# A change to a kernel

A Trainium2 kernel in raw Bass. Each change is traced through the code before it is run; then its result is given, and at the end why.

## The inputs

The reference program's inputs, by name, type and shape:

~~~text
x: float32 [8192, 128]
adj: int32 [8192, 8192]
L1_gnn_W: float32 [128, 128]
L1_gnn_a: float32 [256, 1]
L2_gnn_W: float32 [128, 128]
L2_gnn_a: float32 [256, 1]
L3_gnn_W: float32 [128, 128]
L3_gnn_a: float32 [256]
~~~

## The kernel

This version passes the check below. Parts that the changes do not touch are left out, as marked.

~~~python
from contextlib import ExitStack
import concourse.bass as bass
from concourse import mybir
F32 = mybir.dt.float32
BF16 = mybir.dt.bfloat16
FP8 = mybir.dt.float8e4
I32 = mybir.dt.int32
U32 = mybir.dt.uint32
U8 = mybir.dt.uint8
ALU = mybir.AluOpType
ACT = mybir.ActivationFunctionType
AXX = mybir.AxisListType.X
P = 128
N = 8192
F = 128
T = N // P
HALF = N // 2
SEG = 128
NSEG = N // SEG
SLOTS = 64
GROUPS = 4
PER = SLOTS // GROUPS
CI = 512
NC = N // CI
TC = CI // P
TRB = 8
HT = HALF // P // TRB
BIG = 3.0e38
EPS = 1e-5
THR = 1e-4
QJ = T // 4
WR = 4
def hold(eng, sem, value):
    eng.wait_ge(sem, value)
    if not isinstance(value, int):
        eng.sem_inc(SPARE[0], 1)
SPARE = []
SEMS = []
class Phase:
    def __init__(self, nc):
        self.nc, self.all = nc, []
    def __enter__(self):
        SEMS[:] = [self.take]
        return self
    def take(self, name):
        self.all.append(self.nc.alloc_semaphore(name=name))
        return self.all[-1]
    def __exit__(self, *_):
        self.nc.all_engine_barrier()
        self.nc.clear_and_free_semaphores(self.all)
        self.nc.all_engine_barrier()
class Steps:
    def __init__(self, eng, sem, base=0):
        self.eng, self.sem, self.base, self.n = eng, sem, base, 0
    def did(self, ins):
        self.n += 1
        ins.then_inc(self.sem, 1)
    def settle(self):
        self.eng.wait_ge(self.sem, self.base + self.n)
    def do(self, ins):
        self.did(ins)
        self.settle()
class Tally:
    def __init__(self, eng, sem, start=0):
        self.eng, self.sem, self.n = eng, sem, 0
        self.reg = eng.alloc_register(f"tally_{sem.name}")
        eng.reg_mov(self.reg, start)
    def wait(self, n=1):
        self.eng.reg_add(self.reg, self.reg, n)
        hold(self.eng, self.sem, self.reg)
    def did(self, ins):
        self.n += 1
        ins.then_inc(self.sem, 1)
    def settle(self):
        n, self.n = self.n, 0
        self.wait(n)
    def do(self, ins):
        self.did(ins)
        self.settle()
def neighbour_max(nc, x, adj, mask_t, nm, deg, consts):
    ident_b, iota_b, segbase, = consts
    with ExitStack() as ctx:
        sb = lambda n, s, d: ctx.enter_context(nc.sbuf_tensor(n, s, d))
        sem = SEMS[0]
        adjb = sb("adjb", [P, 2, HALF], I32)
        maskb = sb("maskb", [P, 2, HALF], BF16)
        localb = sb("localb", [P, 2, HALF], BF16)
        stage = sb("stage", [P, T, CI], FP8)
        ring = sb("ring", [P, GROUPS, PER * F], F32)
        top = sb("top", [P, NSEG, 8], F32)
        keys = sb("keys", [P, NSEG * 8], F32)
        srt = sb("srt", [P, SLOTS], F32)
        pad = sb("pad", [P, SLOTS], F32)
        junk = sb("junk", [P, SLOTS], F32)
        idx = sb("idx", [P, 2, SLOTS], U32)
        part = sb("part", [P, GROUPS, F], F32)
        found = sb("found", [P, T], F32)
        degh = sb("degh", [P, T, 2], F32)
        miss = sb("miss", [P, T], F32)
        missed = sb("missed", [P, 1], F32)
        missed_all = sb("missed_all", [P, 1], F32)
        flag = sb("flag", [P, 1], I32)
        tp = [ctx.enter_context(nc.psum_tensor(f"tp{i}", [P, TRB, P], BF16)) for i in range(4)]
        adj_in = [sem("adj_in0"), sem("adj_in1")]
        mask_ready = sem("mask_ready")
        local_made = sem("local_made")
        transposed = sem("transposed")
        evacuated = sem("evacuated")
        stage_out = sem("stage_out")
        dve_step = sem("dve_step")
        idx_ready = sem("idx_ready")
        gathered = [sem(f"gathered{g}") for g in range(GROUPS)]
        ring_used = sem("ring_used")
        missed_ready = sem("missed_ready")
# ... lines 115 to 119 left out
        fb_step = sem("fb_step")
        nm_done = sem("nm_done")
        block = ctx.enter_context(nc.Block())
        x_rows = x
        lim = ring[:, :, :].rearrange("p g n -> p (g n)")
        FJ = 64
        xb = stage[:, :, :].rearrange("p a b -> p (a b)").bitcast(F32)
        tmp = adjb[:, :, :].rearrange("p h n -> p (h n)").bitcast(F32)
        @block.sync
        def _(sp):
            for h in range(2):
                sp.dma_start(adjb[:, h, :], adj[0:P, h * HALF:(h + 1) * HALF]).then_inc(adj_in[h], 16)
            with sp.Fori(1, T) as t:
                for h in range(2):
                    hold(sp, mask_ready, t * 2 - 1 + h)
                    sp.dma_start(adjb[:, h, :], adj[bass.ds(t * P, P), h * HALF:(h + 1) * HALF]).then_inc(adj_in[h], 16)
            sp.wait_ge(flag_ready, 1)
            more = sp.value_load(flag[0:1, 0:1], min_val=0, max_val=1)
            with sp.If(more != 0):
                with sp.Fori(0, T) as t:
                    hold(sp, fb_adj_used, t + 1)
                    sp.dma_start(adjb[:, :, :].rearrange("p h n -> p (h n)"), adj[bass.ds(t * P, P), :]).then_inc(fb_adj, 16)
                    with sp.Fori(0, N // FJ) as s:
                        hold(sp, fb_step, (t * (N // FJ) + s) * 3 + 1)
                        sp.dma_start(
                            xb[:, :].rearrange("p n -> p n"),
                            x_rows[bass.ds(s * FJ, FJ), :].rearrange("j f -> (j f)").partition_broadcast(P),
                        ).then_inc(fb_x, 16)
        @block.gpsimd
        def _(pool):
            with pool.Fori(0, T // 2) as it:
                for k in range(2):
                    hold(pool, idx_ready, it * 2 + k + 1)
                    for g in range(GROUPS):
                        hold(pool, ring_used, (it * 2 + k) * GROUPS + g + 1)
                        for s in range(PER):
                            pool.indirect_dma_start(
                                ring[:, g, s * F:(s + 1) * F], None, x_rows,
                                bass.IndirectOffsetOnAxis(ap=idx[:, k, g * PER + s:g * PER + s + 1], axis=0),
                            ).then_inc(gathered[g], 16)
            pool.wait_ge(missed_ready, 1)
            nc.gpsimd.partition_all_reduce(missed_all[:, :], missed[:, :], P, bass.bass_isa.ReduceOp.max).then_inc(missed_shared, 1)
        @block.scalar
        def _(act):
            act.sem_inc(evacuated, 4)
            act.sem_inc(stage_out, 16)
            with act.Fori(0, T // TC) as it:
                for k in range(TC):
                    t = it * TC + k
                    for h in range(2):
                        hold(act, adj_in[h], (t + 1) * 16)
                        hold(act, local_made, t * 2 + h + 1)
                        hold(act, transposed, t * 8 + (h + 1) * HT)
                        nc.scalar.activation(maskb[:, h, :], adjb[:, h, :], ACT.Sign,
                                             accum_out=degh[:, bass.ds(t, 1), h]).then_inc(mask_ready, 1)
                    if k == 0:
                        hold(act, stage_out, (it + 1) * 16)
                    for b in range(2 * HT):
                        hold(act, transposed, t * 8 + 8 + b + 1)
                        nc.scalar.activation(stage[:, b * TRB:(b + 1) * TRB, k * P:(k + 1) * P],
                                             tp[b % 4][:, :, :], ACT.Copy, saturate=False).then_inc(evacuated, 1)
                hold(act, evacuated, 4 + (it + 1) * 8 * TC)
                act.dma_start(mask_t[bass.ds(it, 1), :, :].rearrange("c p n -> p (c n)"),
                              stage[:, :, :].rearrange("p a b -> p (a b)").bitcast(U8)).then_inc(stage_out, 16)
            act.wait_ge(stage_out, (NC + 1) * 16)
        @block.tensor
        def _(pe):
            pe.sem_inc(transposed, 8)
            with pe.Fori(0, T) as t:
                for h in range(2):
                    pe.wait_ge(mask_ready, t * 2 + h + 1)
                    for b in range(HT):
                        pe.wait_ge(evacuated, t * 8 + h * HT + b + 1)
                        for i in range(TRB):
                            j = (b * TRB + i) * P
                            last = nc.tensor.transpose(tp[(h * HT + b) % 4][:, i, :], maskb[:, h, j:j + P], ident_b[:, :])
                        last.then_inc(transposed, 1)
        @block.vector
        def _(dve):
            dve.sem_inc(local_made, 2)
            dve.sem_inc(ring_used, GROUPS)
            steps = Tally(dve, dve_step)
            def extract(t, k):
                for h in range(2):
                    hold(dve, mask_ready, t * 2 + h + 1)
                    nc.vector.tensor_tensor(
                        out=localb[:, h, :].rearrange("p (s c) -> p s c", c=SEG),
                        in0=maskb[:, h, :].rearrange("p (s c) -> p s c", c=SEG),
                        in1=iota_b[:, :].unsqueeze(1).to_broadcast([P, NSEG // 2, SEG]),
                        op=ALU.mult).then_inc(local_made, 1)
                for h in range(2):
                    hold(dve, local_made, t * 2 + h + 3)
                    for s in range(NSEG // 2):
                        last = nc.vector.max(out=top[:, h * (NSEG // 2) + s, :], in_=localb[:, h, s * SEG:(s + 1) * SEG])
                steps.do(last)
                flat = top[:, :, :].rearrange("p s e -> p (s e)")
                steps.do(nc.vector.scalar_tensor_tensor(out=keys[:, :], in0=flat, scalar=0.0, in1=segbase[:, :], op0=ALU.is_gt, op1=ALU.mult))
                steps.do(nc.vector.tensor_tensor(out=keys[:, :], in0=keys[:, :], in1=flat, op=ALU.add))
                for r in range(SLOTS // 8):
                    steps.do(nc.vector.max(out=srt[:, 8 * r:8 * r + 8], in_=keys[:, :]))
                    steps.do(nc.vector.match_replace(out=keys[:, :], in_to_replace=srt[:, 8 * r:8 * r + 8], in_values=keys[:, :], imm_value=0.0))
                steps.did(nc.vector.tensor_scalar(junk[:, :], srt[:, :], 0.0, 0.0, ALU.is_gt, ALU.add, accum_out=found[:, bass.ds(t, 1)]))
                steps.do(nc.vector.tensor_scalar(pad[:, :], srt[:, :], 0.0, srt[:, 0:1], ALU.is_equal, ALU.mult))
                steps.do(nc.vector.tensor_tensor(out=pad[:, :], in0=pad[:, :], in1=srt[:, :], op=ALU.max))
                steps.did(nc.vector.tensor_scalar(idx[:, k % 2, :], pad[:, :], -1.0, 0.0, ALU.add, ALU.max))
                steps.settle()
                dve.sem_inc(idx_ready, 1)
            def reduce(t):
                for g in range(GROUPS):
                    hold(dve, gathered[g], (t + 1) * 16 * PER)
                    nc.vector.tensor_reduce(part[:, g, :], ring[:, g, :].rearrange("p (k f) -> p f k", f=F), axis=AXX,
                                            op=ALU.max).then_inc(ring_used, 1)
                hold(dve, ring_used, (t + 2) * GROUPS)
                nc.vector.tensor_reduce(nm[:, bass.ds(t, 1), :].rearrange("p o f -> p (o f)"), part[:, :, :].rearrange("p g f -> p f g"), axis=AXX,
                                        op=ALU.max).then_inc(dve_step, 1)
                steps.n += 1
                steps.settle()
            extract(0, 0)
            with dve.Fori(0, T // 2 - 1) as it:
                for k in range(2):
                    extract_at = it * 2 + k + 1
                    extract(extract_at, k + 1)
                    reduce(it * 2 + k)
            extract(T - 1, T - 1)
            reduce(T - 2)
            reduce(T - 1)
            steps.settle()
            dve.wait_ge(mask_ready, 2 * T)
            steps.do(nc.vector.tensor_tensor(out=deg[:, :], in0=degh[:, :, 0], in1=degh[:, :, 1], op=ALU.add))
            steps.do(nc.vector.tensor_tensor(out=miss[:, :], in0=deg[:, :], in1=found[:, :], op=ALU.not_equal))
            nc.vector.tensor_reduce(missed[:, :], miss[:, :], axis=AXX, op=ALU.max).then_inc(missed_ready, 1)
            dve.wait_ge(missed_shared, 1)
            nc.vector.tensor_copy(flag[:, :], missed_all[:, :]).then_inc(flag_ready, 1)
            dve.wait_ge(flag_ready, 1)
            dve.wait_ge(stage_out, (NC + 1) * 16)
            more = dve.value_load(flag[0:1, 0:1], min_val=0, max_val=1)
            with dve.If(more != 0):
# ... lines 257 to 259 left out
                with dve.Fori(0, T) as t:
                    hold(dve, fb_adj, (t + 1) * 16)
                    nc.vector.tensor_scalar(lim, adjb[:, :, :].rearrange("p h n -> p (h n)"), 0.0, 2.0, ALU.not_equal, ALU.mult).then_inc(nm_done, 1)
                    hold(dve, nm_done, t * 3 + 1)
                    nc.vector.tensor_scalar(lim, lim, -1.0, BIG, ALU.add, ALU.mult).then_inc(nm_done, 1)
                    nc.vector.memset(part[:, 0, :], -BIG).then_inc(nm_done, 1)
                    hold(dve, nm_done, t * 3 + 3)
                    with dve.Fori(0, chunks) as s:
# ... lines 268 to 272 left out
                        hold(dve, fb_step, n + 1)
                        nc.vector.tensor_reduce(part[:, 1, :], tmp.rearrange("p (j f) -> p f j", f=F), axis=AXX, op=ALU.max).then_inc(fb_step, 1)
                        hold(dve, fb_step, n + 2)
                        nc.vector.tensor_tensor(out=part[:, 0, :], in0=part[:, 0, :], in1=part[:, 1, :], op=ALU.max).then_inc(fb_step, 1)
                        hold(dve, fb_step, n + 3)
                    nc.vector.tensor_copy(nm[:, bass.ds(t, 1), :].rearrange("p o f -> p (o f)"), part[:, 0, :]).then_inc(fb_adj_used, 1)
                    hold(dve, fb_adj_used, t + 2)
def first_norm(nc, x, X, deg, has, stats):
    with ExitStack() as ctx:
        sem = SEMS[0]
        bn = ctx.enter_context(nc.sbuf_tensor("bn0", [P, T, 6], F32))
        xin = ctx.enter_context(nc.sbuf_tensor("xin", [P, T, F], F32))
        x_in, step, bn_done, ag_done = sem("x_in"), sem("step0"), sem("bn_done"), sem("ag_done")
        block = ctx.enter_context(nc.Block())
        @block.sync
        def _(sp):
            sp.dma_start(xin[:, :, :], x.rearrange("(t p) f -> p t f", p=P)).then_inc(x_in, 16)
        @block.vector
        def _(dve):
            s = Steps(dve, step)
            s.do(nc.vector.tensor_scalar(has[:, :], deg[:, :], 1.0, None, ALU.min))
            s.do(nc.vector.tensor_tensor(out=X[:, :, :], in0=X[:, :, :], in1=has[:, :].unsqueeze(2).to_broadcast([P, T, F]), op=ALU.mult))
            dve.wait_ge(x_in, 16)
            s.do(nc.vector.tensor_tensor(out=X[:, :, :], in0=X[:, :, :], in1=xin[:, :, :], op=ALU.add))
            for t in range(T):
                nc.vector.bn_stats(bn[:, t, :], X[:, t, :]).then_inc(bn_done, 1)
            dve.wait_ge(bn_done, T)
            for t in range(T):
                nc.vector.bn_aggr(stats[:, t, :], bn[:, t, :]).then_inc(ag_done, 1)
            dve.wait_ge(ag_done, T)
# ... lines 303 to 305 left out
    s.do(nc.vector.tensor_tensor(out=X[:, :, :], in0=X[:, :, :], in1=stats[:, :, 0].unsqueeze(2).to_broadcast([P, T, F]), op=ALU.subtract))
    dve.wait_ge(sqrt_done, 1)
    s.do(nc.vector.reciprocal(rstd[:, :], rstd[:, :]))
    s.do(nc.vector.tensor_tensor(out=X[:, :, :], in0=X[:, :, :], in1=rstd[:, :].unsqueeze(2).to_broadcast([P, T, F]), op=ALU.mult))
def attention_layer(nc, layer, W, a_src, a_dst, mask_t, X, has, stats, rstd, ident, lastrow, nhd, dest):
    cut = layer == 1
    with ExitStack() as ctx:
        sb = lambda n, s, d: ctx.enter_context(nc.sbuf_tensor(f"{n}_{layer}", s, d))
        names = [0]
        def sem(n):
            names[0] += 1
            return SEMS[0](f"{n}_{layer}")
        XT = sb("XT", [P, N], F32)
        GX = sb("GX", [P, T, F], F32)
        Wn = sb("Wn", [P, F], F32)
        WT = sb("WT", [P, F], F32)
# ... lines 322 to 327 left out
        D = sb("D", [P, 1], F32)
        nb = sb("nb", [P, 3], F32)
        E = sb("E", [P, T], F32)
        G = sb("G", [P, T], F32)
# ... lines 332 to 336 left out
        banks = [ctx.enter_context(nc.psum_tensor(f"bank{i}_{layer}", [P, 512], F32)) for i in range(8)]
        with ExitStack() as pctx:
            psem = lambda n: SEMS[0](f"{n}_{layer}")
            if cut:
                B = pctx.enter_context(nc.sbuf_tensor("B_1", [P, T], F32))
                rest = pctx.enter_context(nc.sbuf_tensor("rest_1", [P, T], F32))
# ... lines 343 to 349 left out
            NG = T // 4
            @block.sync
            def _(sp):
                sp.dma_start(Wn[:, :], W).then_inc(w_in, 16)
                sp.dma_start(A3[:, 0:1], a_src).then_inc(w_in, 16)
                sp.dma_start(A3[:, 1:2], a_dst).then_inc(w_in, 16)
            @block.gpsimd
            def _(pool):
                pool.wait_ge(dm_sb, 1)
                nc.gpsimd.partition_all_reduce(D[:, :], dm[:, :], P, bass.bass_isa.ReduceOp.max).then_inc(d_all, 1)
            @block.tensor
            def _(pe):
                pe.wait_ge(w_in, 48)
                nc.tensor.transpose(banks[4][:, 0:P], Wn[:, :], ident[:, :]).then_inc(wt_ps, 1)
                pe.wait_ge(wt_sb, 2)
                nc.tensor.matmul(banks[5][:, 0:3], WT[:, :], A3[:, :], start=True, stop=True).then_inc(u_ps, 1)
                if not cut:
                    pe.wait_ge(cm_sb, 1)
                    nc.tensor.matmul(banks[7][:, 0:F], cm[:, :], Wn[:, :], start=True, stop=True).then_inc(wa_ps, 1)
                pe.wait_ge(x_ready, 1)
                for g in range(NG):
                    if g >= 4:
                        pe.wait_ge(ev, g - 3)
                    for k in range(4):
                        last = nc.tensor.transpose(banks[g % 4][:, k * P:(k + 1) * P], X[:, 4 * g + k, :], ident[:, :])
                    last.then_inc(tr, 1)
                pe.wait_ge(u_sb, 2)
                pe.wait_ge(ev, NG)
                for t in range(T):
                    last = nc.tensor.matmul(banks[6][:, 3 * t:3 * t + 3], XT[:, t * P:(t + 1) * P], U3[:, :], start=True, stop=True)
                last.then_inc(sd_ps, 1)
                if not cut:
                    pe.wait_ge(mean_sb, 1)
                    nc.tensor.matmul(banks[4][0:1, 0:F], zc[:, :], Wn[:, :], start=True, stop=True).then_inc(mean_ps, 1)
            @block.scalar
            def _(act):
                act.wait_ge(act_sqrt, 1)
                nc.scalar.activation(rstd[:, :], rstd[:, :], ACT.Sqrt).then_inc(sqrt_done, 1)
                for g in range(NG):
                    act.wait_ge(tr, g + 1)
                    nc.scalar.activation(XT[:, g * CI:(g + 1) * CI], banks[g % 4][:, :], ACT.Copy).then_inc(ev, 1)
                act.wait_ge(nb_sb, 1)
                nc.scalar.activation(E[:, :], sdh[:, :, 1], ACT.Exp, bias=nb[:, 0:1], scale=0.8).then_inc(egb, 1)
                nc.scalar.activation(G[:, :], sdh[:, :, 1], ACT.Exp, bias=nb[:, 1:2], scale=0.2).then_inc(egb, 1)
                if cut:
                    nc.scalar.activation(B[:, :], sdh[:, :, 1], ACT.Exp, bias=nb[:, 2:3]).then_inc(egb, 1)
# ... lines 396 to 443 left out
                    s.do(nc.vector.tensor_scalar(dest["kg"][:, :, 3:6], dest["km"][:, :, 3:6], -1.0, None, ALU.mult))
                    s.do(nc.vector.tensor_copy(dest["km"][:, :, 6], v))
# ... lines 446 to 478 left out
        PO = CI // 2
        made = [0]
        def chunks(eng, chunk, end, say_last=False):
            chunk(0, 0, True)
            with eng.Fori(0, NC // 2 - 1) as it:
                chunk(it * 2 + 1, 1, False)
                chunk(it * 2 + 2, 0, False)
            if say_last:
                chunk(NC - 1, 1, False, True)
            else:
                chunk(NC - 1, 1, False)
            end(NC - 1, 1)
        @block.sync
        def _(sp):
            def load(c, b, k):
                src = mask_t[bass.ds(c, 1), :, :].rearrange("c p (t n) -> p (c t) n", n=CI)
                sp.dma_start(m[:, b, k * QJ:(k + 1) * QJ, :].bitcast(U8), src[:, k * QJ:(k + 1) * QJ, :]).then_inc(mask_in[b][k], 16)
            for b in range(2):
                for k in range(4):
                    load(b, b, k)
            with sp.Fori(0, NC // 2 - 1) as it:
                for b in range(2):
                    for k in range(4):
                        hold(sp, w_made, (it * 2 + b) * T + (k + 1) * QJ)
                        load(it * 2 + b + 2, b, k)
        if not cut:
            @block.gpsimd
            def _(pool):
                def load(c, b):
                    pool.dma_start(nhc[0:1, b, :], nhd[:, bass.ds(c * CI, CI)]).then_inc(nh_in[b], 16)
                for b in range(2):
                    load(b, b)
                with pool.Fori(0, NC // 2 - 1) as it:
                    for b in range(2):
                        hold(pool, post_ps, it * 2 + b + 1)
                        load(it * 2 + b + 2, b)
        @block.tensor
        def _(pe):
            def row_terms(c):
                if cut:
                    pe.wait_ge(rep_used, c + 1)
                nc.tensor.matmul(banks[7][:, :], Urep[:, :], XT[:, bass.ds(c * CI, CI)], start=True, stop=True).then_inc(z_ps, 1)
            def post(c, b):
                if not cut:
                    pe.wait_ge(nh_in[b], (c - b + 2) * 8)
                pe.wait_ge(num_ready, c + 1)
                pe.wait_ge(post_used, c + 1)
                for k in range(TC):
                    out = hb[k // 2]
                    o = (k % 2) * PO
                    lhs = num[:, k * P:(k + 1) * P]
                    if cut:
                        last = nc.tensor.matmul(out[:, o:o + F], lhs, Wn[:, :], start=True, stop=True)
                    else:
                        nc.tensor.matmul(out[:, o:o + F + 1], lhs, Wa[:, :], start=True, stop=False)
                        last = nc.tensor.matmul(out[:, o:o + F + 1], nhc[0:1, b, k * P:(k + 1) * P], mrow[0:1, :], start=False, stop=True)
                last.then_inc(post_ps, 1)
            def chunk(c, b, first, last_chunk=False):
                if first:
                    row_terms(0)
                if cut:
                    for j in range(T):
                        if j == 24 and not first:
                            post(c - 1, 1 - b)
                        g_in_order.wait()
                        nc.tensor.matmul(banks[4][0:8, :], dest["kg"][:, j, :], u[:, j % 4, :], start=(j == 0), stop=False)
                        nc.tensor.matmul(banks[4][0:8, :], dest["km"][:, j, :], m[:, b, j, :], start=False, stop=(j == T - 1)).then_inc(g_used, 1)
                    pe.wait_ge(den_sb, c + 1)
                    pe.wait_ge(z_made, c + 1)
                    for k in range(3):
                        last = nc.tensor.matmul(banks[5 + k][:, :], dest["sel"][0:8, k, :], den7[:, :], start=True, stop=True)
                    last.then_inc(rep_ps, 1)
                for j in range(T):
                    if j == 8 and not first and not cut:
                        post(c - 1, 1 - b)
                    if j == 32 and not last_chunk:
                        row_terms(c + 1)
                    w_in_order.wait()
                    last = nc.tensor.matmul(acc[b][:, :], GX[:, j, :], w[:, j % WR, :], start=(j == 0), stop=(j == T - 1))
                    last.then_inc(w_used, 1)
            w_in_order = Tally(pe, w_made)
            g_in_order = Tally(pe, g_made) if cut else None
            chunks(pe, chunk, post, True)
        @block.scalar
        def _(act):
            def take(c, b):
                hold(act, w_used, WR + (c + 1) * T)
                hold(act, num_used, c + 1)
                if not cut:
                    nc.scalar.activation(num[:, :], acc[b][:, :], ACT.Copy).then_inc(num_ready, 1)
            def expo(c):
                hold(act, mn_done, c + 1)
                nc.scalar.activation(ex[:, :, :], ex[:, :, :], ACT.Exp).then_inc(ex_done, 1)
            def chunk(c, b, first):
                hold(act, q_used, c + 1)
                hold(act, z_ps, c + 1)
                nc.scalar.activation(z[:, b, :], banks[7][:, :], ACT.Relu, bias=D[:, 0:1]).then_inc(z_made, 1)
                hold(act, z_made, c + 1)
                nc.scalar.activation(qb[:, b, :], z[:, b, :], ACT.Exp, scale=-0.8).then_inc(q_ready, 1)
                if cut:
                    if not first:
                        expo(c - 1)
                    hold(act, g_used, 4 + (c + 1) * T)
                    nc.scalar.activation(den7[:, :], banks[4][0:8, :], ACT.Copy).then_inc(den_sb, 1)
                    hold(act, chain, c * 8 + 3)
                    nc.scalar.activation(theta[:, :], den[:, :], ACT.Ln, scale=THR).then_inc(ln_done, 1)
                    hold(act, chain, c * 8 + 8)
                    nc.scalar.activation(theta[:, :], theta[:, :], ACT.Exp).then_inc(th_done, 1)
                elif not first:
                    take(c - 1, 1 - b)
                    expo(c - 1)
            def end(c, b):
                if not cut:
                    take(c, b)
                expo(c)
            chunks(act, chunk, end)
# ... lines 595 to 671 left out
                    def keep(j):
                        nc.vector.scalar_tensor_tensor(out=u[:, j % 4, :], in0=theta[:, :], scalar=E[:, j:j + 1], in1=m[:, b, j, :],
                                                       op0=ALU.is_le, op1=ALU.mult).then_inc(u_made, 1)
# ... lines 675 to 693 left out
            def wait_of(c, b):
                return (c - b + 2) * 8
# ... lines 696 to 699 left out
            chunks(dve, chunk, end)
def program(nc, x, adj, W1, a1, W2, a2, W3, a3, out):
    mask_t = nc.dram_tensor("mask_t", [NC, P, T * CI], U8, kind="Internal").ap()
    nhd = nc.dram_tensor("nhd", [1, N], F32, kind="Internal").ap()
    with ExitStack() as ctx:
        SPARE[:] = [ctx.enter_context(nc.semaphore("spare"))]
        sb = lambda n, s, d: ctx.enter_context(nc.sbuf_tensor(n, s, d))
        X = sb("X", [P, T, F], F32)
        ident = sb("ident", [P, P], F32)
        lastrow = sb("lastrow", [P, P], F32)
        deg = sb("deg", [P, T], F32)
        has = sb("has", [P, T], F32)
        nohas = sb("nohas", [P, T], F32)
        nhT = sb("nhT", [T, P], F32)
        stats = sb("stats", [P, T, 2], F32)
        rstd = sb("rstd", [P, T], F32)
        kg = sb("kg", [P, T, 8], BF16)
        km = sb("km", [P, T, 8], BF16)
        sel = sb("sel", [8, 3, P], F32)
        with Phase(nc), ExitStack() as c0:
            sb0 = lambda n, s, d: c0.enter_context(nc.sbuf_tensor(n, s, d))
            ident_b = sb0("ident_b", [P, P], BF16)
            iota_i = sb0("iota_i", [P, NSEG * 8], I32)
            iota_b = sb0("iota_b", [P, SEG], BF16)
            segbase = sb0("segbase", [P, NSEG * 8], F32)
            with ExitStack() as c1:
                made, used, again = (SEMS[0](n) for n in ("made", "used", "again"))
                block = c1.enter_context(nc.Block())
                @block.gpsimd
                def _(pool):
                    s = Steps(pool, made)
                    s.do(nc.gpsimd.memset(ident[:, :], 0.0))
                    s.do(nc.gpsimd.affine_select(out=ident[:, :], in_=ident[:, :], compare_op=ALU.not_equal, fill=1.0, base=0, pattern=[[-1, P]], channel_multiplier=1))
                    s.do(nc.gpsimd.memset(lastrow[:, :], 0.0))
                    s.do(nc.gpsimd.affine_select(out=lastrow[:, :], in_=lastrow[:, :], compare_op=ALU.not_equal, fill=1.0, base=-(P - 1), pattern=[[0, P]], channel_multiplier=1))
                    s.do(nc.gpsimd.iota(iota_i[:, 0:SEG], pattern=[[1, SEG]], base=1, channel_multiplier=0))
                    pool.wait_ge(used, 2)
                    s.do(nc.gpsimd.iota(iota_i[:, :], pattern=[[SEG, NSEG], [0, 8]], base=0, channel_multiplier=0))
                    s.do(nc.gpsimd.memset(sel[:, :, :], 1.0))
                    for k in range(3):
                        s.do(nc.gpsimd.affine_select(out=sel[:, k, :], in_=sel[:, k, :], compare_op=ALU.is_ge, fill=0.0, base=-3 * k, pattern=[[0, P]], channel_multiplier=1))
                        hi = (2, 5, 6)[k]
                        s.do(nc.gpsimd.affine_select(out=sel[:, k, :], in_=sel[:, k, :], compare_op=ALU.is_ge, fill=0.0, base=hi, pattern=[[0, P]], channel_multiplier=-1))
                @block.vector
                def _(dve):
                    dve.wait_ge(made, 5)
                    nc.vector.tensor_copy(ident_b[:, :], ident[:, :]).then_inc(used, 1)
                    nc.vector.tensor_copy(iota_b[:, :], iota_i[:, 0:SEG]).then_inc(used, 1)
                    dve.wait_ge(made, 6)
                    nc.vector.tensor_copy(segbase[:, :], iota_i[:, :]).then_inc(again, 1)
                    dve.wait_ge(again, 1)
            neighbour_max(nc, x, adj, mask_t, X, deg, (ident_b, iota_b, segbase))
            first_norm(nc, x, X, deg, has, stats)
        with Phase(nc), ExitStack() as c2:
            tps = c2.enter_context(nc.psum_tensor("tps", [T, P], F32))
# ... lines 755 to 757 left out
            def _(dve):
                nc.vector.tensor_scalar(nohas[:, :], has[:, :], -1.0, 1.0, ALU.mult, ALU.add).then_inc(a, 1)
                dve.wait_ge(b, 1)
                nc.vector.tensor_copy(nhT[:, :], tps[:, :]).then_inc(c, 1)
            @block.tensor
            def _(pe):
                pe.wait_ge(a, 1)
                nc.tensor.transpose(tps[:, :], nohas[:, :], ident[:, :]).then_inc(b, 1)
            @block.sync
            def _(sp):
                sp.wait_ge(c, 1)
                sp.dma_start(nhd.rearrange("o (t p) -> (o t) p", p=P), nhT[:, :]).then_inc(d, 16)
                sp.wait_ge(d, 16)
        dest = {"kg": kg, "km": km, "sel": sel}
        with Phase(nc):
            attention_layer(nc, 1, W1, a1[0:F, :], a1[F:2 * F, :], mask_t, X, has, stats, rstd, ident, lastrow, nhd, dest)
        with Phase(nc):
# ... lines 775 to 781 left out
            def _(dve):
                normalise(nc, dve, want, got, Steps(dve, step), X, stats, rstd)
                dve.sem_inc(ready, 1)
            @block.scalar
            def _(act):
                act.wait_ge(want, 1)
                nc.scalar.activation(rstd[:, :], rstd[:, :], ACT.Sqrt).then_inc(got, 1)
            @block.sync
            def _(sp):
                sp.wait_ge(ready, 1)
                sp.dma_start(out.rearrange("(t p) f -> p t f", p=P), X[:, :, :]).then_inc(done, 16)
                sp.wait_ge(done, 16)
_INS = ["x", "adj", "L1_gnn_W", "L1_gnn_a", "L2_gnn_W", "L2_gnn_a", "L3_gnn_W", "L3_gnn_a"]
def kernel(**inputs):
# ... lines 796 to 800 left out
    for name in _INS:
# ... lines 802 to 805 left out
        args.append(nc.dram_tensor(f"in_{name}", a.shape, mybir.dt.from_np(a.dtype), kind="ExternalInput").ap())
    out = nc.dram_tensor("out", (N, F), F32, kind="ExternalOutput").ap()
# ... lines 808 to 811 left out
~~~

## The check

Each version is built for the chip and then run in the instruction-level simulator with its race detector on. The run must end, and the outputs must be finite and agree with the reference within bounds. A version can fail by a data race, a semaphore race, a deadlock, NaN or inf, wrong values, a read of memory that it has not written, or a refusal by the build. The simulator fills memory that was never written with NaN and refuses most reads of bytes that still belong to an earlier tile.

## Change 1, to the kernel above

~~~diff
--- before.py
+++ after.py
@@ -17,7 +17,7 @@
 HALF = N // 2
 SEG = 128
 NSEG = N // SEG
-SLOTS = 64
+SLOTS = 40
 GROUPS = 4
 PER = SLOTS // GROUPS
 CI = 512
@@ -77,36 +77,56 @@
     def do(self, ins):
         self.did(ins)
         self.settle()
-def neighbour_max(nc, x, adj, mask_t, nm, deg, consts):
-    ident_b, iota_b, segbase, = consts
+def neighbour_max(nc, x, adj, mask_t, x_ext, nm, deg, consts):
+    ident_b, iota_b, segbase = consts
     with ExitStack() as ctx:
         sb = lambda n, s, d: ctx.enter_context(nc.sbuf_tensor(n, s, d))
         sem = SEMS[0]
         adjb = sb("adjb", [P, 2, HALF], I32)
         maskb = sb("maskb", [P, 2, HALF], BF16)
-        localb = sb("localb", [P, 2, HALF], BF16)
+        localb = sb("localb", [P, HALF], BF16)
         stage = sb("stage", [P, T, CI], FP8)
         ring = sb("ring", [P, GROUPS, PER * F], F32)
-        top = sb("top", [P, NSEG, 8], F32)
-        keys = sb("keys", [P, NSEG * 8], F32)
+        xs = sb("xs", [P, 3, T, F], BF16)
+        top = sb("top", [P, NSEG, 8], BF16)
+        keys = sb("keys", [P, NSEG, 8], F32)
         srt = sb("srt", [P, SLOTS], F32)
         pad = sb("pad", [P, SLOTS], F32)
-        junk = sb("junk", [P, SLOTS], F32)
+        junk = sb("junk", [P, T], F32)
         idx = sb("idx", [P, 2, SLOTS], U32)
-        part = sb("part", [P, GROUPS, F], F32)
+        part = sb("part", [P, GROUPS + NSEG // 8, F], F32)
+        pen = sb("pen", [P, 2, T], BF16)
+        pen_t = sb("pen_t", [T, 2, P], BF16)
+        counts = sb("counts", [P, T], F32)
+        several = sb("several", [P, T], F32)
         found = sb("found", [P, T], F32)
-        degh = sb("degh", [P, T, 2], F32)
-        miss = sb("miss", [P, T], F32)
+        due = sb("due", [P, T], F32)
         missed = sb("missed", [P, 1], F32)
         missed_all = sb("missed_all", [P, 1], F32)
         flag = sb("flag", [P, 1], I32)
-        tp = [ctx.enter_context(nc.psum_tensor(f"tp{i}", [P, TRB, P], BF16)) for i in range(4)]
+        ones = sb("ones", [P, 1], BF16)
+        tp = [ctx.enter_context(nc.psum_tensor(f"tp{i}", [P, TRB, P], BF16)) for i in range(2)]
+        cnt = ctx.enter_context(nc.psum_tensor("cnt", [P, T], F32))
+        pen_ps = ctx.enter_context(nc.psum_tensor("pen_ps", [T, P], BF16))
+        sums = [ctx.enter_context(nc.psum_tensor(f"sums{i}", [P, 8, F], F32)) for i in range(2)]
+        x_in = sem("x_in")
+        x_copied = sem("x_copied")
+        split = sem("split")
+        low_ready = sem("low_ready")
+        low_in = sem("low_in")
         adj_in = [sem("adj_in0"), sem("adj_in1")]
         mask_ready = sem("mask_ready")
         local_made = sem("local_made")
         transposed = sem("transposed")
         evacuated = sem("evacuated")
         stage_out = sem("stage_out")
+        counted = sem("counted")
+        cnt_used = sem("cnt_used")
+        pen_ready = sem("pen_ready")
+        pen_turned = sem("pen_turned")
+        pen_in = sem("pen_in")
+        sums_ready = sem("sums_ready")
+        sums_used = sem("sums_used")
         dve_step = sem("dve_step")
         idx_ready = sem("idx_ready")
         gathered = [sem(f"gathered{g}") for g in range(GROUPS)]
@@ -120,13 +140,13 @@
         fb_step = sem("fb_step")
         nm_done = sem("nm_done")
         block = ctx.enter_context(nc.Block())
-        x_rows = x
-        lim = ring[:, :, :].rearrange("p g n -> p (g n)")
+        lim = xs[:, :, :, :].rearrange("p k t f -> p (k t f)").bitcast(F32)[:, 0:N]
         FJ = 64
         xb = stage[:, :, :].rearrange("p a b -> p (a b)").bitcast(F32)
         tmp = adjb[:, :, :].rearrange("p h n -> p (h n)").bitcast(F32)
         @block.sync
         def _(sp):
+            sp.dma_start(nm[:, :, :], x.rearrange("(t p) f -> p t f", p=P)).then_inc(x_in, 16)
             for h in range(2):
                 sp.dma_start(adjb[:, h, :], adj[0:P, h * HALF:(h + 1) * HALF]).then_inc(adj_in[h], 16)
             with sp.Fori(1, T) as t:
@@ -142,11 +162,15 @@
                     with sp.Fori(0, N // FJ) as s:
                         hold(sp, fb_step, (t * (N // FJ) + s) * 3 + 1)
                         sp.dma_start(
-                            xb[:, :].rearrange("p n -> p n"),
-                            x_rows[bass.ds(s * FJ, FJ), :].rearrange("j f -> (j f)").partition_broadcast(P),
+                            xb, x[bass.ds(s * FJ, FJ), :].rearrange("j f -> (j f)").partition_broadcast(P),
                         ).then_inc(fb_x, 16)
         @block.gpsimd
         def _(pool):
+            pool.dma_start(x_ext[0:N, :], x).then_inc(x_copied, 16)
+            pool.wait_ge(low_ready, 1)
+            pool.dma_start(x_ext[N:N + 1, :], part[0:1, 0, :]).then_inc(low_in, 16)
+            pool.wait_ge(x_copied, 16)
+            pool.wait_ge(low_in, 16)
             with pool.Fori(0, T // 2) as it:
                 for k in range(2):
                     hold(pool, idx_ready, it * 2 + k + 1)
@@ -154,100 +178,157 @@
                         hold(pool, ring_used, (it * 2 + k) * GROUPS + g + 1)
                         for s in range(PER):
                             pool.indirect_dma_start(
-                                ring[:, g, s * F:(s + 1) * F], None, x_rows,
+                                ring[:, g, s * F:(s + 1) * F], None, x_ext,
                                 bass.IndirectOffsetOnAxis(ap=idx[:, k, g * PER + s:g * PER + s + 1], axis=0),
                             ).then_inc(gathered[g], 16)
             pool.wait_ge(missed_ready, 1)
             nc.gpsimd.partition_all_reduce(missed_all[:, :], missed[:, :], P, bass.bass_isa.ReduceOp.max).then_inc(missed_shared, 1)
         @block.scalar
         def _(act):
-            act.sem_inc(evacuated, 4)
+            act.sem_inc(evacuated, 2)
             act.sem_inc(stage_out, 16)
-            with act.Fori(0, T // TC) as it:
+            def turn_in(t, k):
+                hold(act, pen_turned, t + 1)
+                nc.scalar.activation(pen_t[:, k % 2, :], pen_ps[:, :], ACT.Copy).then_inc(pen_in, 1)
+            def stages(it, first):
                 for k in range(TC):
                     t = it * TC + k
                     for h in range(2):
                         hold(act, adj_in[h], (t + 1) * 16)
                         hold(act, local_made, t * 2 + h + 1)
                         hold(act, transposed, t * 8 + (h + 1) * HT)
-                        nc.scalar.activation(maskb[:, h, :], adjb[:, h, :], ACT.Sign,
-                                             accum_out=degh[:, bass.ds(t, 1), h]).then_inc(mask_ready, 1)
+                        nc.scalar.activation(maskb[:, h, :], adjb[:, h, :], ACT.Sign).then_inc(mask_ready, 1)
                     if k == 0:
                         hold(act, stage_out, (it + 1) * 16)
                     for b in range(2 * HT):
                         hold(act, transposed, t * 8 + 8 + b + 1)
                         nc.scalar.activation(stage[:, b * TRB:(b + 1) * TRB, k * P:(k + 1) * P],
-                                             tp[b % 4][:, :, :], ACT.Copy, saturate=False).then_inc(evacuated, 1)
-                hold(act, evacuated, 4 + (it + 1) * 8 * TC)
+                                             tp[b % 2][:, :, :], ACT.Copy, saturate=False).then_inc(evacuated, 1)
+                    if k or not first:
+                        turn_in(t - 1, k - 1)
+                hold(act, evacuated, 2 + (it + 1) * 8 * TC)
                 act.dma_start(mask_t[bass.ds(it, 1), :, :].rearrange("c p n -> p (c n)"),
                               stage[:, :, :].rearrange("p a b -> p (a b)").bitcast(U8)).then_inc(stage_out, 16)
+            stages(0, True)
+            with act.Fori(1, T // TC) as it:
+                stages(it, False)
+            turn_in(T - 1, T - 1)
             act.wait_ge(stage_out, (NC + 1) * 16)
         @block.tensor
         def _(pe):
             pe.sem_inc(transposed, 8)
-            with pe.Fori(0, T) as t:
-                for h in range(2):
-                    pe.wait_ge(mask_ready, t * 2 + h + 1)
-                    for b in range(HT):
-                        pe.wait_ge(evacuated, t * 8 + h * HT + b + 1)
-                        for i in range(TRB):
-                            j = (b * TRB + i) * P
-                            last = nc.tensor.transpose(tp[(h * HT + b) % 4][:, i, :], maskb[:, h, j:j + P], ident_b[:, :])
-                        last.then_inc(transposed, 1)
+            pe.wait_ge(split, 5)
+            def sum_groups(t, k):
+                hold(pe, pen_ready, t + 1)
+                nc.tensor.transpose(pen_ps[:, :], pen[:, k % 2, :], ident_b[:, :]).then_inc(pen_turned, 1)
+                pe.wait_ge(pen_in, t + 1)
+                for e in range(NSEG // 8):
+                    pe.wait_ge(sums_used, t * (NSEG // 8) + e + 1)
+                    for half in range(2):
+                        g0 = 8 * e + 4 * half
+                        nc.tensor.matmul(sums[e % 2][:, 4 * half:4 * half + 4, :].rearrange("p g f -> p (g f)"), pen_t[:, k % 2, :],
+                                         ident_b[0:T, g0:g0 + 4].unsqueeze(2).to_broadcast([T, 4, F]), start=True, stop=False, skip_group_check=True)
+                        for g in range(4):
+                            for part_ in range(3):
+                                last = nc.tensor.matmul(sums[e % 2][:, 4 * half + g, :], stage[:, g0 + g, k * P:(k + 1) * P], xs[:, part_, g0 + g, :],
+                                                        start=False, stop=(part_ == 2), skip_group_check=True)
+                    last.then_inc(sums_ready, 1)
+            def tiles(it, first):
+                for k in range(TC):
+                    t = it * TC + k
+                    for h in range(2):
+                        pe.wait_ge(mask_ready, t * 2 + h + 1)
+                        for b in range(HT):
+                            pe.wait_ge(evacuated, t * 8 + h * HT + b + 1)
+                            for i in range(TRB):
+                                j = (b * TRB + i) * P
+                                last = nc.tensor.transpose(tp[(h * HT + b) % 2][:, i, :], maskb[:, h, j:j + P], ident_b[:, :])
+                            last.then_inc(transposed, 1)
+                    hold(pe, evacuated, t * 8 + 8 + 2)
+                    hold(pe, cnt_used, t + 1)
+                    for g in range(T):
+                        last = nc.tensor.matmul(cnt[:, g:g + 1], stage[:, g, k * P:(k + 1) * P], ones[:, :], start=True, stop=True)
+                    last.then_inc(counted, 1)
+                    if k or not first:
+                        sum_groups(t - 1, (k - 1) % TC)
+            tiles(0, True)
+            with pe.Fori(1, T // TC) as it:
+                tiles(it, False)
+            sum_groups(T - 1, TC - 1)
         @block.vector
         def _(dve):
             dve.sem_inc(local_made, 2)
             dve.sem_inc(ring_used, GROUPS)
+            dve.sem_inc(sums_used, 2)
+            dve.sem_inc(cnt_used, 1)
             steps = Tally(dve, dve_step)
+            nc.vector.memset(part[0:1, 0, :], -BIG).then_inc(low_ready, 1)
+            steps.do(nc.vector.memset(ones[:, :], 1.0))
+            dve.wait_ge(x_in, 16)
+            for k in range(3):
+                nc.vector.tensor_copy(xs[:, k, :, :], nm[:, :, :]).then_inc(split, 1)
+                dve.wait_ge(split, 2 * k + 1)
+                if k < 2:
+                    nc.vector.tensor_tensor(out=nm[:, :, :], in0=nm[:, :, :], in1=xs[:, k, :, :], op=ALU.subtract).then_inc(split, 1)
+                    dve.wait_ge(split, 2 * k + 2)
+            dve.wait_ge(low_in, 16)
             def extract(t, k):
                 for h in range(2):
                     hold(dve, mask_ready, t * 2 + h + 1)
                     nc.vector.tensor_tensor(
-                        out=localb[:, h, :].rearrange("p (s c) -> p s c", c=SEG),
+                        out=localb[:, :].rearrange("p (s c) -> p s c", c=SEG),
                         in0=maskb[:, h, :].rearrange("p (s c) -> p s c", c=SEG),
                         in1=iota_b[:, :].unsqueeze(1).to_broadcast([P, NSEG // 2, SEG]),
                         op=ALU.mult).then_inc(local_made, 1)
-                for h in range(2):
                     hold(dve, local_made, t * 2 + h + 3)
                     for s in range(NSEG // 2):
-                        last = nc.vector.max(out=top[:, h * (NSEG // 2) + s, :], in_=localb[:, h, s * SEG:(s + 1) * SEG])
-                steps.do(last)
-                flat = top[:, :, :].rearrange("p s e -> p (s e)")
-                steps.do(nc.vector.scalar_tensor_tensor(out=keys[:, :], in0=flat, scalar=0.0, in1=segbase[:, :], op0=ALU.is_gt, op1=ALU.mult))
-                steps.do(nc.vector.tensor_tensor(out=keys[:, :], in0=keys[:, :], in1=flat, op=ALU.add))
+                        last = nc.vector.max(out=top[:, h * (NSEG // 2) + s, :], in_=localb[:, s * SEG:(s + 1) * SEG])
+                    steps.do(last)
+                hold(dve, counted, t + 1)
+                nc.vector.tensor_copy(counts[:, :], cnt[:, :]).then_inc(cnt_used, 1)
+                hold(dve, cnt_used, t + 2)
+                c = counts[:, :]
+                nc.vector.tensor_scalar(pen[:, k % 2, :], c, 1.0, -BIG, ALU.not_equal, ALU.mult).then_inc(pen_ready, 1)
+                steps.did(nc.vector.tensor_scalar(several[:, :], c, 2.0, None, ALU.is_ge))
+                steps.did(nc.vector.tensor_reduce(deg[:, bass.ds(t, 1)], c, axis=AXX, op=ALU.add))
+                steps.settle()
+                steps.did(nc.vector.tensor_tensor(out=junk[:, :], in0=several[:, :], in1=c, op=ALU.mult))
+                steps.do(nc.vector.scalar_tensor_tensor(out=keys[:, :, :], in0=top[:, :, :], scalar=0.0, in1=segbase[:, :, :], op0=ALU.is_gt, op1=ALU.mult))
+                steps.did(nc.vector.tensor_reduce(due[:, bass.ds(t, 1)], junk[:, :], axis=AXX, op=ALU.add))
+                steps.do(nc.vector.tensor_tensor(out=keys[:, :, :], in0=keys[:, :, :], in1=top[:, :, :], op=ALU.add))
+                steps.do(nc.vector.tensor_tensor(out=keys[:, :, :], in0=keys[:, :, :], in1=several[:, :].unsqueeze(2).to_broadcast([P, NSEG, 8]), op=ALU.mult))
                 for r in range(SLOTS // 8):
-                    steps.do(nc.vector.max(out=srt[:, 8 * r:8 * r + 8], in_=keys[:, :]))
-                    steps.do(nc.vector.match_replace(out=keys[:, :], in_to_replace=srt[:, 8 * r:8 * r + 8], in_values=keys[:, :], imm_value=0.0))
-                steps.did(nc.vector.tensor_scalar(junk[:, :], srt[:, :], 0.0, 0.0, ALU.is_gt, ALU.add, accum_out=found[:, bass.ds(t, 1)]))
-                steps.do(nc.vector.tensor_scalar(pad[:, :], srt[:, :], 0.0, srt[:, 0:1], ALU.is_equal, ALU.mult))
-                steps.do(nc.vector.tensor_tensor(out=pad[:, :], in0=pad[:, :], in1=srt[:, :], op=ALU.max))
-                steps.did(nc.vector.tensor_scalar(idx[:, k % 2, :], pad[:, :], -1.0, 0.0, ALU.add, ALU.max))
-                steps.settle()
+                    steps.do(nc.vector.max(out=srt[:, 8 * r:8 * r + 8], in_=keys[:, :, :]))
+                    if r + 1 < SLOTS // 8:
+                        steps.do(nc.vector.match_replace(out=keys[:, :, :], in_to_replace=srt[:, 8 * r:8 * r + 8], in_values=keys[:, :, :], imm_value=0.0))
+                steps.do(nc.vector.tensor_scalar(pad[:, :], srt[:, :], 0.0, float(N + 1), ALU.is_equal, ALU.mult))
+                steps.do(nc.vector.scalar_tensor_tensor(out=idx[:, k % 2, :], in0=srt[:, :], scalar=-1.0, in1=pad[:, :], op0=ALU.add, op1=ALU.add))
                 dve.sem_inc(idx_ready, 1)
-            def reduce(t):
+                steps.do(nc.vector.tensor_scalar(pad[:, :], srt[:, :], 0.0, None, ALU.is_gt))
+                steps.do(nc.vector.tensor_reduce(found[:, bass.ds(t, 1)], pad[:, :], axis=AXX, op=ALU.add))
+            def finish(t):
+                for e in range(NSEG // 8):
+                    hold(dve, sums_ready, t * (NSEG // 8) + e + 1)
+                    nc.vector.tensor_reduce(part[:, GROUPS + e, :], sums[e % 2][:, :, :].rearrange("p g f -> p f g"), axis=AXX,
+                                            op=ALU.max).then_inc(sums_used, 1)
                 for g in range(GROUPS):
                     hold(dve, gathered[g], (t + 1) * 16 * PER)
                     nc.vector.tensor_reduce(part[:, g, :], ring[:, g, :].rearrange("p (k f) -> p f k", f=F), axis=AXX,
                                             op=ALU.max).then_inc(ring_used, 1)
                 hold(dve, ring_used, (t + 2) * GROUPS)
-                nc.vector.tensor_reduce(nm[:, bass.ds(t, 1), :].rearrange("p o f -> p (o f)"), part[:, :, :].rearrange("p g f -> p f g"), axis=AXX,
-                                        op=ALU.max).then_inc(dve_step, 1)
-                steps.n += 1
-                steps.settle()
+                hold(dve, sums_used, (t + 1) * (NSEG // 8) + 2)
+                steps.do(nc.vector.tensor_reduce(nm[:, bass.ds(t, 1), :].rearrange("p o f -> p (o f)"), part[:, :, :].rearrange("p g f -> p f g"),
+                                                 axis=AXX, op=ALU.max))
             extract(0, 0)
             with dve.Fori(0, T // 2 - 1) as it:
                 for k in range(2):
-                    extract_at = it * 2 + k + 1
-                    extract(extract_at, k + 1)
-                    reduce(it * 2 + k)
+                    extract(it * 2 + k + 1, k + 1)
+                    finish(it * 2 + k)
             extract(T - 1, T - 1)
-            reduce(T - 2)
-            reduce(T - 1)
-            steps.settle()
-            dve.wait_ge(mask_ready, 2 * T)
-            steps.do(nc.vector.tensor_tensor(out=deg[:, :], in0=degh[:, :, 0], in1=degh[:, :, 1], op=ALU.add))
-            steps.do(nc.vector.tensor_tensor(out=miss[:, :], in0=deg[:, :], in1=found[:, :], op=ALU.not_equal))
-            nc.vector.tensor_reduce(missed[:, :], miss[:, :], axis=AXX, op=ALU.max).then_inc(missed_ready, 1)
+            finish(T - 2)
+            finish(T - 1)
+            steps.do(nc.vector.tensor_tensor(out=due[:, :], in0=due[:, :], in1=found[:, :], op=ALU.not_equal))
+            nc.vector.tensor_reduce(missed[:, :], due[:, :], axis=AXX, op=ALU.max).then_inc(missed_ready, 1)
             dve.wait_ge(missed_shared, 1)
             nc.vector.tensor_copy(flag[:, :], missed_all[:, :]).then_inc(flag_ready, 1)
             dve.wait_ge(flag_ready, 1)
@@ -282,7 +363,7 @@
         sem = SEMS[0]
         bn = ctx.enter_context(nc.sbuf_tensor("bn0", [P, T, 6], F32))
         xin = ctx.enter_context(nc.sbuf_tensor("xin", [P, T, F], F32))
-        x_in, step, bn_done, ag_done = sem("x_in"), sem("step0"), sem("bn_done"), sem("ag_done")
+        x_in, step, bn_done, ag_done = sem("x_again"), sem("step0"), sem("bn_done"), sem("ag_done")
         block = ctx.enter_context(nc.Block())
         @block.sync
         def _(sp):
@@ -700,6 +781,7 @@
             chunks(dve, chunk, end)
 def program(nc, x, adj, W1, a1, W2, a2, W3, a3, out):
     mask_t = nc.dram_tensor("mask_t", [NC, P, T * CI], U8, kind="Internal").ap()
+    x_ext = nc.dram_tensor("x_ext", [N + 1, F], F32, kind="Internal").ap()
     nhd = nc.dram_tensor("nhd", [1, N], F32, kind="Internal").ap()
     with ExitStack() as ctx:
         SPARE[:] = [ctx.enter_context(nc.semaphore("spare"))]
@@ -713,16 +795,14 @@
         nhT = sb("nhT", [T, P], F32)
         stats = sb("stats", [P, T, 2], F32)
         rstd = sb("rstd", [P, T], F32)
-        kg = sb("kg", [P, T, 8], BF16)
-        km = sb("km", [P, T, 8], BF16)
         sel = sb("sel", [8, 3, P], F32)
         with Phase(nc), ExitStack() as c0:
             sb0 = lambda n, s, d: c0.enter_context(nc.sbuf_tensor(n, s, d))
             ident_b = sb0("ident_b", [P, P], BF16)
-            iota_i = sb0("iota_i", [P, NSEG * 8], I32)
             iota_b = sb0("iota_b", [P, SEG], BF16)
-            segbase = sb0("segbase", [P, NSEG * 8], F32)
+            segbase = sb0("segbase", [P, NSEG, 8], F32)
             with ExitStack() as c1:
+                iota_i = c1.enter_context(nc.sbuf_tensor("iota_i", [P, NSEG * 8], I32))
                 made, used, again = (SEMS[0](n) for n in ("made", "used", "again"))
                 block = c1.enter_context(nc.Block())
                 @block.gpsimd
@@ -746,9 +826,9 @@
                     nc.vector.tensor_copy(ident_b[:, :], ident[:, :]).then_inc(used, 1)
                     nc.vector.tensor_copy(iota_b[:, :], iota_i[:, 0:SEG]).then_inc(used, 1)
                     dve.wait_ge(made, 6)
-                    nc.vector.tensor_copy(segbase[:, :], iota_i[:, :]).then_inc(again, 1)
+                    nc.vector.tensor_copy(segbase[:, :, :].rearrange("p s e -> p (s e)"), iota_i[:, :]).then_inc(again, 1)
                     dve.wait_ge(again, 1)
-            neighbour_max(nc, x, adj, mask_t, X, deg, (ident_b, iota_b, segbase))
+            neighbour_max(nc, x, adj, mask_t, x_ext, X, deg, (ident_b, iota_b, segbase))
             first_norm(nc, x, X, deg, has, stats)
         with Phase(nc), ExitStack() as c2:
             tps = c2.enter_context(nc.psum_tensor("tps", [T, P], F32))
@@ -768,6 +848,8 @@
                 sp.wait_ge(c, 1)
                 sp.dma_start(nhd.rearrange("o (t p) -> (o t) p", p=P), nhT[:, :]).then_inc(d, 16)
                 sp.wait_ge(d, 16)
+        kg = sb("kg", [P, T, 8], BF16)
+        km = sb("km", [P, T, 8], BF16)
         dest = {"kg": kg, "km": km, "sel": sel}
         with Phase(nc):
             attention_layer(nc, 1, W1, a1[0:F, :], a1[F:2 * F, :], mask_t, X, has, stats, rstd, ident, lastrow, nhd, dest)
~~~

### Trace

1. Hunks in order.
- `SLOTS` 64 to 40, so `PER` is 10.
- `neighbour_max` gains `x_ext`. `localb` is halved; `top` is BF16; `keys` is 3-D.
- New SBUF: `xs`, `pen`, `pen_t`, `counts`, `several`, `due`, `ones`. `part` has 12 rows.
- PSUM: two `tp`, `cnt`, `pen_ps`, two `sums`. Thirteen semaphores are added.
- `lim` moves into `xs`.
- SP loads `nm`; Pool fills `x_ext` and gathers from it.
- ACT and PE peel trip 0 and add `turn_in`, counts and `sum_groups`.
- DVE splits x, masks keys by `several`, and `finish` replaces `reduce`.
- `x_in` is renamed in `first_norm`; `iota_i` moves into `c1`; `kg` and `km` are allocated later.

2. SBUF space in bytes per partition.
- Large: `adjb` 32768, `maskb` 16384, `localb` 8192, `stage` 32768, `ring` 20480, `xs` 49152. Sum 159744.
- `top` 1024, `keys` 2048, `srt`+`pad`+`junk`+`idx` 896, `part` 6144, `pen`+`pen_t` 512, four [P,T] F32 1024, small ones about 128 with padding. Sum 171520.
- Outer: `X` 32768, others through `sel` 4608; `ident_b`, `iota_b`, `segbase` 2560. Sum 39936.
- Total 211456. The Trainium skill's SBUF page leaves about 208 KiB, 212992, so roughly 1.5 KiB remains. Keeping `kg` and `km` there would have overflowed. It fits.

3. PSUM. `tp` takes 2 KiB each, `sums` 4096 bytes each, `cnt` and `pen_ps` 256 bytes each. At whole banks this is 2+1+1+4 = 8, exactly full. Each `sums` half is 512 fp32, one bank if starts are bank aligned. Whether the raw allocator pads `cnt` and `pen_ps` to a bank is not printed; this remains a small build risk.

4. Does freeing `iota_i` let SP's first `adjb` load race the `segbase` copy? DVE ends with `dve.wait_ge(again, 1)` inside its block. PE reads `ident_b`, made in the earlier block, with no semaphore of its own for it; the block boundary joining engines covers both uses. `xin` in `first_norm` rests on the same boundary.

5. Start-up. `x_in` reaches 16 before the split. `split`: copy 1, subtract 2, copy 3, subtract 4, copy 5, each waited at `2*k+1` or `2*k+2`. PE waits 5. `ones` is settled before the split, so PE's wait covers it. `part[0:1, 0, :]` goes memset, `low_ready`, DMA, `low_in`; both Pool and DVE wait on 16, so DVE does not overwrite it early. Pool also waits `x_copied` before gathering. All N+1 rows are written first.

6. `tp` with two buffers. `evacuated` starts at 2. Transposed batch n waits for n+1, hence n-1 real evacuations, so batch n-2 is gone. Tile 0: batch 0 waits 1, batch 2 waits 3. Tile 63, batch 7: 512 of the final 514. `b % 2` and `(h * HT + b) % 2` agree since HT is 4. PE's count waits `t*8+8+2`, all eight evacuations of t.

7. Stage reuse. Does ACT overwrite columns that `sum_groups` still reads? Tile 3 is summed during tile 4, reading slot 3. Slot 3 is rewritten at tile 7, after `transposed` for tile 7. The Trainium skill's tensor-engine page says MATMULs complete in program order, so the tile-3 sums are complete by then. Slot 0 at tile 4 follows `sum_groups(0)` likewise. The outgoing DMA is guarded by `stage_out` at k == 0.

8. Penalty slots. DVE writes `pen[:, k % 2]` by parity of t: 0, 1, 2 in the loop, 63 last. ACT at k=0 uses `-1 % 2` = 1 for tile 3; PE uses `(k-1) % TC` = 3, slot 1. Tile 63 uses slot 1 everywhere. Slot t is rewritten at t+2, after `finish(t)` waited for `sums_ready`. `pen_ps` is rewritten only after PE waited `pen_in` for the previous tile.

9. `sums` counts. `sums_used` starts at 2; group n waits n+1, so reductions through n-2 are complete. t=0: e=2 waits 3, one reduction. t=63, e=7 waits 512. `finish` waits `(t+1)*8+2`, all of its reductions, before reading `part`. `cnt_used`: start 1, PE waits t+1, DVE copies and waits t+2. While DVE reads one `sums`, PE writes banks of the other.

10. Is there a cycle? For tile t, PE transposes, counts, then sums t-1. DVE's `extract(t)` needs from PE only `counted` t, issued before `sum_groups(t-1)`; then `finish(t-1)` frees `sums`. ACT evacuates t before `turn_in(t-1)`, whose `pen_turned` PE signals after the count. Trip t=1: mask, transposes, evacuation, count 1, pen 0 turned, pen_in 1, sums, finish 0. It proceeds. At t=63 the peeled tails match: `sum_groups(T-1)`, `turn_in(T-1)`, `finish(T-1)`.

11. Accumulation bits. The penalty matmul has `start=True` over all 512 columns of one bank, clearing and setting its bits; twelve matmuls without start then add. The skill's PSUM rule gives penalty plus three parts. No second start hits that bank before the read. K=64 operands both start at partition 0; FP8 with BF16 operands already occurs with `km` and `m`.

12. Values. With count 1 the penalty is zero and three BF16 parts rebuild about 24 bits of x. Otherwise -3e38 is added, which BF16 holds finitely. For count ≥ 2, keys survive `several`. Empty slots give -1 + 8193 = 8192, row N, which holds -BIG. A full key of 8192 gives 8191. An isolated row becomes -3e38, then `has` = 0 makes it zero, not NaN. `due` versus `found` counts keys in multi-neighbour segments; a segment above 8 or a row above 40 raises the fallback.

13. DVE hazards. `localb` is rewritten after `steps.do(last)` in each half. `junk` settles before `due` reads it, because the following `do` counts both. `idx` slot t is rewritten after `finish(t)` saw all gathers: 160 per group and tile. `pad` is rewritten after the index step settles. `maskb` reuse still follows `local_made` and `transposed`.

14. Fallback. `lim` takes 32768 of 49152 bytes of `xs`, last read by PE before final `sums_ready`. `xb` over `stage` awaits `fb_step`; its first increment is in left-out lines, but DVE passes `stage_out` before entering that branch. Shapes are unchanged.

15. Operand forms. `max` and `match_replace` now take contiguous [P,64,8] inputs, 512 elements as before; the Trainium skill does not say how the builder treats the extra dimension. The broadcast moving operand is a zero step in a free dimension.

16. Weighing. No ordering or value fault was found. Residual risks are the tight SBUF and PSUM totals and the 3-D forms. The riskiest new access is PE's delayed read of `stage`, closed by ACT's `hold(act, transposed, t * 8 + 8 + b + 1)` with PE's program order. The forecast is a pass.

Verdict before the run: it passes the check (chance of passing: 80 in 100).

### Result

The version passed the check.

## Why change 1 passed

A near version failed with a data race:

~~~text
PsumBankConflict: PSUM bank conflict (core 0): PE WRITE(cnt) and the earlier DVE READ(cnt) both use PSUM bank 2, partitions 0-31, and nothing orders them: the earlier instruction is DVE instruction #80 and engine PE is only synchronized with DVE instructions through #44.
Prior Instruction I-4040 : DVE TensorTensor out=[dt.float32@junk_set:[[64, 128], [1, 64]]] in=[dt.float32@several_set:[[64, 128], [1, 64]], dt.float32@cnt_set:[[128, 128], [1, 64]]] op=AluOpType.mult  update:S[dve_step]++1
[cut]
~~~

From that version to this one (the hunks that bear on the fault; one other is left out):

~~~diff
--- before.py
+++ after.py
@@ -98,4 +98,5 @@
         pen = sb("pen", [P, 2, T], BF16)
         pen_t = sb("pen_t", [T, 2, P], BF16)
+        counts = sb("counts", [P, T], F32)
         several = sb("several", [P, T], F32)
         found = sb("found", [P, T], F32)
@@ -106,5 +107,5 @@
         ones = sb("ones", [P, 1], BF16)
         tp = [ctx.enter_context(nc.psum_tensor(f"tp{i}", [P, TRB, P], BF16)) for i in range(2)]
-        cnt = ctx.enter_context(nc.psum_tensor("cnt", [P, 2, T], F32))
+        cnt = ctx.enter_context(nc.psum_tensor("cnt", [P, T], F32))
         pen_ps = ctx.enter_context(nc.psum_tensor("pen_ps", [T, P], BF16))
         sums = [ctx.enter_context(nc.psum_tensor(f"sums{i}", [P, 8, F], F32)) for i in range(2)]
@@ -121,4 +122,5 @@
         stage_out = sem("stage_out")
         counted = sem("counted")
+        cnt_used = sem("cnt_used")
         pen_ready = sem("pen_ready")
         pen_turned = sem("pen_turned")
@@ -244,6 +246,7 @@
                             last.then_inc(transposed, 1)
                     hold(pe, evacuated, t * 8 + 8 + 2)
+                    hold(pe, cnt_used, t + 1)
                     for g in range(T):
-                        last = nc.tensor.matmul(cnt[:, k % 2, g:g + 1], stage[:, g, k * P:(k + 1) * P], ones[:, :], start=True, stop=True)
+                        last = nc.tensor.matmul(cnt[:, g:g + 1], stage[:, g, k * P:(k + 1) * P], ones[:, :], start=True, stop=True)
                     last.then_inc(counted, 1)
                     if k or not first:
@@ -258,7 +261,8 @@
             dve.sem_inc(ring_used, GROUPS)
             dve.sem_inc(sums_used, 2)
+            dve.sem_inc(cnt_used, 1)
             steps = Tally(dve, dve_step)
             nc.vector.memset(part[0:1, 0, :], -BIG).then_inc(low_ready, 1)
-            steps.did(nc.vector.memset(ones[:, :], 1.0))
+            steps.do(nc.vector.memset(ones[:, :], 1.0))
             dve.wait_ge(x_in, 16)
             for k in range(3):
@@ -282,5 +286,7 @@
                     steps.do(last)
                 hold(dve, counted, t + 1)
-                c = cnt[:, k % 2, :]
+                nc.vector.tensor_copy(counts[:, :], cnt[:, :]).then_inc(cnt_used, 1)
+                hold(dve, cnt_used, t + 2)
+                c = counts[:, :]
                 nc.vector.tensor_scalar(pen[:, k % 2, :], c, 1.0, -BIG, ALU.not_equal, ALU.mult).then_inc(pen_ready, 1)
                 steps.did(nc.vector.tensor_scalar(several[:, :], c, 2.0, None, ALU.is_ge))
~~~

The count matrix is where this version could most easily have broken: PE rewrites `cnt` for every tile, and DVE reads it for every tile. Here DVE reads `cnt` once, in `nc.vector.tensor_copy(counts[:, :], cnt[:, :]).then_inc(cnt_used, 1)`, and all later arithmetic uses the SBUF copy. `cnt_used` starts at 1, and the copy of tile t raises it to t+2. PE's `hold(pe, cnt_used, t + 1)` for tile t+1 asks for t+2, so that copy is complete before the bank is written. In the other direction DVE waits on `counted`.

The near version relied on two slots, `cnt[:, k % 2, g:g + 1]`, with no wait by PE, before its counts of tile 1, for DVE's reads of tile 0's slot. Both slots of `[P, 2, T]` F32 take 512 bytes and lie in one bank. PE could therefore write tile 1's counts while DVE still read tile 0's `c = cnt[:, k % 2, :]`. The message names that pair: PE WRITE(cnt) against DVE's multiply of `several` by `cnt`, in bank 2, partitions 0-31, with PE synchronized only through DVE instruction #44.

The rule comes from the message and the PSUM page alike: order accesses by bank and quadrant, not by address. On a chip the page gives `PSUM_COLLISION`; that was not run.

The trace in hindsight. The forecast was right. Step 9 decided it, with `cnt_used` "start 1, PE waits t+1, DVE copies and waits t+2"; step 16 ranked the `stage` read as riskier.

Step 1 is false: "Thirteen semaphores are added"; the diff adds twelve. Step 2 is false: "`pen`+`pen_t` 512"; they take 256 + 512 = 768 bytes, so the total is 211712 and about 1,100 bytes remain below about 212,800. The conclusion that it fits stands.

The pass settles the doubts on PSUM placement in step 3 and on the operand forms in step 15, for the build and simulator. Step 14 rested on left-out `fb_step` lines, and step 11 on the unprinted declaration of `m`.

To carry over. When a change double-buffers a small PSUM tensor between PE and DVE, compute whether both slots share a 2 KiB bank; if they do, check that PE waits for DVE's last read of the bank, not merely of the slot.
